# A change to a kernel

A Trainium2 kernel in raw Bass. Each change is traced through the code before it is run; then its result is given, and at the end why.

## The inputs

From the reference program:

~~~python
kernel_name = 'mk_gnn_resnorm_d4_gnn_r64_8f796e'
~~~

The reference program's inputs, by name, type and shape:

~~~text
x: float32 [100000, 32]
src: int32 [25000]
dst: int32 [25000]
edge_attr_3: float32 [25000, 3]
edge_attr_5: float32 [25000, 5]
edge_type_86: int32 [25000]
edge_weight: float32 [25000]
edge_weight1: float32 [25000, 1]
L0_gnn_W: float32 [32, 32]
L0_gnn_b: float32 [32]
L0_gnn_gamma: float32 [32]
L0_gnn_beta: float32 [32]
L1_gnn_weight: float32 [16, 32, 32]
L1_gnn_w_comp: float32 [86, 16]
L1_gnn_self_loop_weight: float32 [32, 32]
L1_gnn_A1_w: float32 [32, 32]
L1_gnn_A1_b: float32 [32]
L1_gnn_A2_w: float32 [32, 32]
L1_gnn_A2_b: float32 [32]
L1_gnn_rel_emb: float32 [86, 32]
L3_gnn_W: float32 [6, 8, 8]
~~~

## The kernel

This version passes the check below. Parts that the changes do not touch are left out, as marked.

~~~python
from contextlib import ExitStack
import concourse.bass as bass
from concourse import mybir
N, E, D = 100000, 25000, 32
BLOCKS, TILES = 4, 7
BLOCK = TILES * 32
CHUNK = BLOCKS * BLOCK
CHUNKS = -(-E // CHUNK)
PAIRS = CHUNKS // 2
PT = 2 * TILES
PAIR = 2 * CHUNK
RING = 2
ROUNDS = PAIRS // RING
# ... lines 14 to 19 left out
BASES, RELS = 16, 86
SH = 9
PLANES = 6 + SH
# ... lines 23 to 26 left out
DSTEPS = 2 * PAIRS
DSTRIDE = (N - 128 * DK) // (DSTEPS - 1)
assert (N - 128 * DK) % (DSTEPS - 1) == 0 and CHUNKS == 2 * RING * ROUNDS and LEFT * STATK == N - STATS * 128 * STATK
# ... lines 30 to 33 left out
CUR, Q1, Q2, CO, QW = 0, 32, 64, 96, 112
def at(n):
    return slice(n, n + 1) if isinstance(n, int) else bass.ds(n, 1)
def whole(t):
    return t[tuple([slice(None)] * len(t.shape))]
def build(nc, x, src, dst, attr3, attr5, etype, ew, ew1, bgb_in, w_gcn, w2, w4, wq, relc, wcat, cg, wt,
# ... lines 40 to 43 left out
    with ctx:
        def sb(name, shape, dt=fp32):
            return ctx.enter_context(nc.sbuf_tensor(name, shape, dt))
        def sem(name):
            return ctx.enter_context(nc.semaphore(name))
        Z = sb("Z", [128, PAIRS, PT, 2 * D])
        P = sb("P", [128, PAIRS, PT, D])
# ... lines 51 to 57 left out
        scal = sb("scal", [128, PLANES, PAIRS, PT])
        srcs, dsts, degree, ends, weight, home = (scal[:, k] for k in range(6))
        dinv = sb("dinv", [128, PAIRS, PT])
        dis = sb("dis", [128, PAIRS, PT])
        endinv = sb("endinv", [128, PAIRS, PT])
        minus = sb("minus", [128, PAIRS, PT])
        norm2 = sb("norm2", [128, PAIRS, PT])
        i_src = sb("i_src", [128, PAIRS, PT], i32)
        i_dst = sb("i_dst", [128, PAIRS, PT], i32)
        i_aug = sb("i_aug", [128, PAIRS, PT], i32)
        i_out = sb("i_out", [128, PAIRS, PT], i32)
        i_ptr = sb("i_ptr", [128, PAIRS, PT], i32)
        i_home = sb("i_home", [128, PAIRS, PT], i32)
        idx2 = sb("idx2", [128, RING, PT], i32)
        trow = sb("trow", [128, PAIRS, PT, 4])
# ... lines 73 to 77 left out
        left = planes[:, 3 * PLANES * BLOCK:3 * PLANES * BLOCK + 7 * PAIRS * PT].rearrange("p (k c t) -> p k c t", k=7, t=PT)
# ... lines 79 to 81 left out
        cgs = wide[0:D, 0:6 * D * SH].rearrange("p (k f n) -> p k f n", k=6, f=D)
        bs2 = wide[0:D, 6 * D * SH:7 * D * SH].rearrange("p (f n) -> p f n", n=SH)
        by_rows = wide[0:ROWS, 7 * D * SH:]
# ... lines 85 to 92 left out
        oh = wide[:, 0:PAIR].rearrange("p (h e) -> p h e", h=2)
        types = wide[:, PAIR:2 * PAIR].bitcast(i32)
        prod = wide[:, 2 * PAIR:2 * PAIR + 4 * D * BASES].rearrange("p (q k n) -> p q k n", q=2, k=2)
        wide2 = sb("wide2", [128, PAIR + PT * (QW + D)])
        stx = wide2[:, 0:2 * STATK * D].rearrange("p (q k f) -> p q k f", q=2, f=D)
        sta = wide2[:, 2 * STATK * D:2 * STATK * (D + AUG)].rearrange("p (q k f) -> p q k f", q=2, f=AUG)
        fx = wide2[:, 0:PAIR].rearrange("p (q e) -> p q e", q=2)
        pz = wide2[:, PAIR:PAIR + PT * 2 * D].rearrange("p (t f) -> p t f", f=2 * D)
        cur = wide2[:, PAIR:PAIR + 2 * PT * D].rearrange("p (q t f) -> p q t f", q=2, f=D)
        qs = wide2[:, PAIR + 2 * PT * D:PAIR + PT * (QW + D)].rearrange("p (t f) -> p t f", f=QW - D)
# ... lines 103 to 116 left out
        ob = sb("ob", [128, PT, D])
        ca = sb("ca", [128, PT, BASES])
# ... lines 119 to 132 left out
        wqs = sb("wqs", [128, QW])
        relcs = sb("relcs", [128, D + BASES])
        wcs = sb("wcs", [128, D * BASES])
        relno = sb("relno", [128, 1])
        wts = sb("wts", [32, 6, D])
        bs = sb("bs", [128, D, SH])
        bank = [ctx.enter_context(nc.psum_tensor(f"bank{i}", [128, 512], fp32)) for i in range(8)]
        G = bank[7][0:32, 0:D + 1]
# ... lines 141 to 150 left out
        staged = each("staged", "D T A R O1 O2 O3 H")
        used = each("used", "A O1 O2 O3")
        stored = each("stored", "B R O1 O2 O3")
        turned = each("turned", "B R H")
        fx_set = each("fx_set", "B R H")
        var_set = each("var_set", "B R O3 H")
        std_set = each("std_set", "B R O3 H")
        gathered = {n: [sem(f"gathered_{n}{j}") for j in range(RING)] for n in "D T A R O1 O2 O3 H".split()}
        scattered = [sem(f"scattered{j}") for j in range(RING)]
        tabled = {n: [sem(f"tabled_{n}{j}") for j in range(RING)] for n in "B R O1 O2 O3".split()}
        (copied_a, gram_set, gram_used, pz_set, bn_out, bn_used, types_in, types_read, q_set, q_out, q_used, dot_set, tanh_set,
         xb_set_r, xb_used_r, xb_set_h, xb_used_h, rows_set) = (sem(n) for n in (
             "copied_a gram_set gram_used pz_set bn_out bn_used types_in types_read q_set q_out q_used dot_set tanh_set "
             "xb_set_r xb_used_r xb_set_h xb_used_h rows_set").split())
# ... lines 165 to 173 left out
        def hold(eng, semaphore, value, passed=None):
            if isinstance(value, int):
                if value > 0:
                    eng.wait_ge(semaphore, value)
            else:
                eng.wait_ge(semaphore, value)
                if passed is not None:
                    eng.sem_inc(passed, 1)
        def last(c):
            return isinstance(c, int) and c >= PAIRS
# ... lines 184 to 187 left out
        turns = ((bank[0], bank[1]), (bank[6], bank[7]))
# ... lines 189 to 191 left out
        def _(sp):
            for t, a in ((idn, ident), (own, own_in), (bown, own_blocks), (relno, relno_in), (wg, w_gcn), (w2s, w2), (w4s, w4), (wqs, wq),
                         (relcs, relc), (wcs, wcat), (cgs, cg), (wts, wt), (bgb, bgb_in.unsqueeze(0).broadcast_to([128, 3, D]))):
# ... lines 195 to 216 left out
            def load_stat(q, n0, parts):
                rows = x[n0:n0 + parts * STATK] if isinstance(n0, int) else x[bass.ds(n0, parts * STATK)]
                sp.dma_start(stx[0:parts, q], rows.rearrange("(p k) f -> p k f", k=STATK)).then_inc(stx_in[q], 16)
            def store_stat(q, n0, parts):
                rows = aug[n0:n0 + parts * STATK] if isinstance(n0, int) else aug[bass.ds(n0, parts * STATK)]
# ... lines 222 to 236 left out
            def store_table(name, table, c, j, rows):
                hold(sp, stored[name], c + 1)
                view = table.rearrange("(c p t) f -> c p t f", p=128, t=PT)[at(c)]
                sp.dma_start(view.rearrange("c p t f -> (c p) t f"), rows).then_inc(tabled[name][j], 16)
            def dense_rows(t, k):
                n = 128 * DK
                v = t[k * DSTRIDE:k * DSTRIDE + n] if isinstance(k, int) else t[bass.ds(k * DSTRIDE, n)]
                return v.rearrange("(p k) f -> p (k f)", k=DK)
            def dense_store(k):
                hold(sp, d_set, k + 1)
                sp.dma_start(dense_rows(out, k), do_).then_inc(d_out, 16)
            def dense_load(k):
                hold(sp, d_y, k)
                sp.dma_start(dx, dense_rows(x, k)).then_inc(d_in, 16)
            def b_round(r):
                for j in range(RING):
                    c = RING * r + j
                    store_table("B", tab_b, c, j, chunk(Z, c, D))
            rounds(sp, b_round)
            def load_types(c):
                n = min(PAIR, E - c * PAIR) if isinstance(c, int) else PAIR
                row = etype[c * PAIR:c * PAIR + n] if isinstance(c, int) else etype[bass.ds(c * PAIR, n)]
                hold(sp, types_read, c)
                sp.dma_start(types[:, 0:n], row.unsqueeze(0).broadcast_to([128, n])).then_inc(types_in, 16)
            def r_round(r):
                for j in range(RING):
                    c = RING * r + j
                    if not last(c + 1):
                        load_types(c + 1)
                    store_table("R", tab_r, c, j, chunk(Z, c, D))
            load_types(0)
            rounds(sp, r_round)
            dense_load(0)
            for name, table, first in (("O1", tab_o1, 0), ("O2", tab_o2, PAIRS)):
                def o_round(r, name=name, table=table, first=first):
                    for j in range(RING):
                        store_table(name, table, RING * r + j, j, ob[:, :, :])
                        k = first + RING * r + j
                        dense_store(k)
                        if not (isinstance(k, int) and k == DSTEPS - 1):
                            dense_load(k + 1)
                rounds(sp, o_round)
            def o3_round(r):
                for j in range(RING):
                    c = RING * r + j
                    store_table("O3", tab_o3, c, j, chunk(Z, c, D))
            rounds(sp, o3_round)
            sp.wait_ge(d_out, 16 * DSTEPS)
        @block.gpsimd
        def _(pool):
            def gather(name, table, rows, c, j, width=D):
                hold(pool, staged[name], c + 1, pool_passed)
                for t in range(PT):
                    nc.gpsimd.indirect_dma_start(
                        slot[:, j, t, 0:width], None, table, bass.IndirectOffsetOnAxis(ap=idx[:, j, t:t + 1], axis=0),
                        bounds_check=rows - 1, oob_is_err=False).then_inc(gathered[name][j], 16)
                if name == "R":
                    for t in range(PT):
                        nc.gpsimd.indirect_dma_start(
                            slot[:, j, t, D:2 * D], None, table, bass.IndirectOffsetOnAxis(ap=idx2[:, j, t:t + 1], axis=0),
                            bounds_check=rows - 1, oob_is_err=False).then_inc(gathered[name][j], 16)
            def gathers(name, table, rows, width=D):
                def body(r):
                    for j in range(RING):
                        gather(name, table, rows, RING * r + j, j, width)
# ... lines 302 to 317 left out
            for name, prev, table in (("R", "B", tab_b), ("O1", "R", tab_r), ("O2", "O1", tab_o1), ("O3", "O2", tab_o2)):
                for q in range(2):
                    pool.wait_ge(tabled[prev][q], 16 * PAIRS // 2)
                gathers(name, table, ROWS * BLOCK)
            for q in range(2):
                pool.wait_ge(tabled["O3"][q], 16 * PAIRS // 2)
            pool.wait_ge(d_out, 16 * DSTEPS)
# ... lines 325 to 330 left out
            def h_round(r):
                for j in range(RING):
                    c = RING * r + j
                    gather("H", tab_o3, ROWS * BLOCK, c, j)
                    if not (isinstance(c, int) and c == 0):
                        scatter(c - 1, (j - 1) % RING)
            rounds(pool, h_round)
            scatter(PAIRS - 1, (PAIRS - 1) % RING)
# ... lines 339 to 341 left out
        def _(act):
# ... lines 343 to 367 left out
            def a_round(r):
                for j in range(RING):
# ... lines 370 to 372 left out
                    if not last(c + RING):
# ... lines 374 to 378 left out
            def root(name, c, n=2 * PT):
                hold(act, var_set[name], c + 1)
                nc.scalar.activation(ystd[:, 0:n], yvar[:, 0:n], ACT.Sqrt, bias=eps[:, 0:1], scale=1.0 / D).then_inc(std_set[name], 1)
            def evacuate(name, c, h, k):
                a, b = turns[h]
                hold(act, turned[name], c + 1)
                copy(fx[0:k, h, 0:512], a[0:k, :])
                copy(fx[0:k, h, 512:CHUNK], b[0:k, 0:CHUNK - 512]).then_inc(fx_set[name], 1)
            act.wait_ge(bn_set, 1)
            def fetch_b(c):
                hold(act, turned["B"], 2 * c)
                copy(pz[:, :, 0:D], chunk(Z, c, 0, D))
                copy(pz[:, :, D:], chunk(P, c, 0, D)).then_inc(pz_set, 1)
                for h in range(2):
                    hold(act, bn_out, 2 * c + h - 1)
                    evacuate("B", 2 * c + h, h, 2 * D)
            fetch_b(0)
            def b_round(r):
                for j in range(RING):
                    c = RING * r + j
                    if not last(c + 1):
                        fetch_b(c + 1)
                    root("B", c)
            rounds(act, b_round)
            act.wait_ge(stored["B"], PAIRS)
            def stage_r(c, j):
                copy(idx2[:, j, :], col(i_home, c))
                stage("R", c, j, Z, i_ptr)
            for c in range(RING):
                stage_r(c, c)
            def fetch_r(c, j):
# ... lines 410 to 417 stand in the diff
                        copy(cur[:, j, TILES * h + lo:TILES * h + hi], q[:, :, 0:D])
                        op = copy(qs[:, TILES * h + lo:TILES * h + hi], q[:, :, D:])
                    op.then_inc(q_out, 1)
                hold(act, dot_set, c + 1)
                nc.scalar.activation(att[:, 1], att[:, 0], ACT.Tanh).then_inc(tanh_set, 1)
            fetch_r(0, 0)
            def r_round(r):
                for j in range(RING):
                    c = RING * r + j
                    if not last(c + RING):
                        hold(act, turned["R"], 2 * c + 2)
                        stage_r(c + RING, j)
                    if not last(c + 1):
                        hold(act, stored["R"], c)
                        fetch_r(c + 1, (j + 1) % RING)
                    root("R", c)
            rounds(act, r_round)
            def dense(k):
                hold(act, d_turned, k + 1)
                hold(act, d_prod, k)
                copy(dxt[:, 0:512], bank[0][:, :])
                copy(dxt[:, 512:1024], bank[1][:, :]).then_inc(d_xt, 1)
                hold(act, d_c1, k + 1)
                nc.scalar.activation(dq, dc, ACT.Square).then_inc(d_q1, 1)
                hold(act, d_v1, k + 1)
                nc.scalar.activation(dstd[:, :], dvar[:, :], ACT.Sqrt, bias=eps[:, 1:2], scale=(1.0 + EPS) / D).then_inc(d_s1, 1)
                hold(act, d_x2, k + 1)
                nc.scalar.activation(dq, dy, ACT.Relu, scale=1.0 - ALPHA).then_inc(d_relu, 1)
                hold(act, d_c2, k + 1)
                nc.scalar.activation(dy, dq, ACT.Square).then_inc(d_q2, 1)
                hold(act, d_v2, k + 1)
                nc.scalar.activation(dstd[:, :], dvar[:, :], ACT.Sqrt, bias=eps[:, 1:2], scale=(1.0 + EPS) / D).then_inc(d_s2, 1)
            for name, prev, rows in (("O1", "R", Z), ("O2", "O1", P), ("O3", "O2", P)):
                act.wait_ge(stored[prev], PAIRS)
                for c in range(RING):
                    stage(name, c, c, rows, i_ptr)
                def o_round(r, name=name, rows=rows):
                    for j in range(RING):
                        c = RING * r + j
                        if not last(c + RING):
                            hold(act, used[name], c + 1)
                            stage(name, c + RING, j, rows, i_ptr)
                        if name == "O3":
                            root(name, c)
                        else:
                            dense((0 if name == "O1" else PAIRS) + c)
                rounds(act, o_round)
            act.wait_ge(stored["O3"], PAIRS)
            for c in range(RING):
                stage("H", c, c, Z, i_ptr)
            def fetch_h(c):
                for h in range(2):
                    hold(act, xb_set_h, TILES * (2 * c + h - 1))
                    evacuate("H", 2 * c + h, h, D)
            fetch_h(0)
            def h_round(r):
                for j in range(RING):
                    c = RING * r + j
# ... lines 476 to 484 stand in the diff
            v = nc.vector
            def settle():
                v.drain()
            v.memset(whole(bs), 0.0)
            for t, value in ((bdst, FAR), (bprev, FAR), (bnext, FAR), (bsrc, 0)):
                v.memset(t[:, :], value)
            for t, value in ((planes[:, 0:2 * PLANES * BLOCK], 0.0), (by_rows[:, 0:12 * BLOCK], 0.0), (brow, 0.0), (zer, 0.0), (ones, 1.0), (eps[:, 0:1], EPS),
                             (eps[:, 1:2], EPS * EPS), (slot, 0.0), (trow, 0.0), (sta, 0.0)):
                v.memset(whole(t), value)
            settle()
            v.memset(bprev[0:1, 0:1], -1)
            v.memset(sta[:, :, :, D:D + 1], 1.0)
            v.memset(sta[:, :, :, D + 2:D + 3], float(NOWHERE))
            settle()
            v.memset(run[:, 0:1], 0.0).then_inc(cleared, 1)
            dve.wait_ge(blocks_in, 16 * 17)
            v.tensor_tensor(bcont, bdst[:, :], bprev[:, :], ALU.is_equal)
            v.tensor_tensor(bp[:, 3], bdst[:, :], bnext[:, :], ALU.not_equal)
            v.tensor_copy(bp[:, 0], bsrc[:, :])
            v.tensor_copy(bp[:, 1], bdst[:, :])
            v.tensor_copy(bp[:, 7:10], raw3.rearrange("p (e k) -> p k e", k=3))
# ... lines 506 to 522 left out
            v.tensor_copy(brow[0:1, 0, 0:ROWS], bank[6][0:1, 0:ROWS])
            v.tensor_copy(brow[0:1, 1, 0:ROWS], bank[6][0:1, 128:128 + ROWS])
            v.tensor_copy(brow[0:1, 3, 0:ROWS], bank[6][0:1, 256:256 + ROWS])
            v.tensor_copy(brow[0:1, 4, 0:ROWS], bank[6][0:1, 384:384 + ROWS])
# ... lines 527 to 532 left out
            v.tensor_copy(bcarry[:, :], bank[6][0:ROWS, 256:258])
# ... lines 534 to 539 left out
            for h in range(2):
                v.tensor_copy(scal[:, :, :, TILES * h:TILES * (h + 1)].rearrange("p k c t -> p k t c"),
                              raw.rearrange("p (k t c) -> p k t c", k=PLANES, t=TILES)[:, :, :, h:CHUNKS:2])
# ... lines 543 to 572 left out
                v.tensor_copy(idx[:, j, :], col(i_dst, c)).then_inc(staged["D"], 1)
            for c in range(RING):
                stage_d(c, c)
            def d_round(r):
                for j in range(RING):
                    c = RING * r + j
                    hold(dve, gathered["D"][j], GATHER * (r + 1))
                    v.tensor_copy(chunk(Z, c, D), slot[:, j, :, 0:D])
                    settle()
                    if not last(c + RING):
                        stage_d(c + RING, j)
            rounds(dve, d_round)
            def t_round(r):
                for j in range(RING):
                    c = RING * r + j
                    hold(dve, gathered["T"][j], GATHER * r)
                    v.tensor_copy(tslot[:, j], trow[:, at(c)].rearrange("p c t f -> p (c t) f"))
                    v.tensor_copy(idx[:, j, :], col(i_aug, c)).then_inc(staged["T"], 1)
            rounds(dve, t_round)
            for k in range(6):
                w_ = over(wts[:, k], SH)
                v.tensor_tensor(bs[0:D] if k == 0 else bs2, cgs[:, k], w_, ALU.mult)
                settle()
                if k:
                    v.tensor_tensor(bs[0:D], bs[0:D], bs2, ALU.add)
# ... lines 598 to 608 stand in the diff
                n = 2 * BLOCKS
                ends_ = through[:, c * n:(c + 1) * n] if isinstance(c, int) else through[:, bass.ds(c * n, n)]
                v.tensor_tensor_scan(run[:, 1:n + 1], ends_, blk[:, :], run[:, 0:1], ALU.mult, ALU.add)
                settle()
                for q in range(BLOCKS):
# ... lines 614 to 625 stand in the diff
            v.memset(gr, 1.0)
            settle()
            dve.wait_ge(masks_in, 16 * (2 * BLOCKS + 1))
            def a_round(r):
                for j in range(RING):
                    c = RING * r + j
                    hold(dve, gathered["A"][j], GATHER * (r + 1))
                    s = slot[:, j]
                    v.tensor_tensor(sw[:, :], col(weight, c), s[:, :, D], ALU.mult)
                    v.tensor_tensor(col(norm2, c), col(weight, c), s[:, :, D + 1], ALU.mult)
                    v.tensor_copy(col(i_ptr, c), s[:, :, D + 2])
                    v.tensor_tensor(msg2[:, :, :], chunk(Z, c, D), over(col(endinv, c)), ALU.mult)
                    settle()
                    v.tensor_tensor(msg[:, :, :], s[:, :, 0:D], over(sw[:, :]), ALU.mult)
                    settle()
                    v.tensor_tensor(msg[:, :, :], msg[:, :, :], msg2[:, :, :], ALU.add).then_inc(used["A"], 1)
                    settle()
                    sum_runs(c)
                    v.tensor_tensor(msg2[:, :, :], agg[:, :, :], over(col(dinv, c)), ALU.mult)
                    settle()
                    v.tensor_copy(chunk(P, c), msg2[:, :, :])
                    hold(dve, gram_used, c)
# ... lines 648 to 657 left out
            v.tensor_scalar(st[:, 0], bank[6][:, 0:D], 1.0 / N, None, ALU.mult)
            v.tensor_tensor(vv[:, :], bank[6][0:32, 64:64 + D], wg[:, :], ALU.mult).then_inc(vv_set, 1)
            dve.wait_ge(square_done, 1)
            v.tensor_scalar(st[:, 1], bank[6][:, 128:128 + D], 1.0 / N, None, ALU.mult)
# ... lines 662 to 686 left out
            v.memset(fx[64:128], 0.0)
            settle()
            v.memset(fx[64:65], 1.0)
# ... lines 690 to 707 left out
            def b_round(r):
                for j in range(RING):
                    c = RING * r + j
                    for h in range(2):
                        hold(dve, bn_out, 2 * c + h + 1)
                        e = slice(h * PT, (h + 1) * PT)
                        v.scalar_tensor_tensor(y[:, e], bank[2 + h][:, 0:PT * D].rearrange("p (n f) -> p n f", f=D), 0.0, pairs(c)[:, e],
# ... lines 715 to 719 left out
            def basis(name, c, j, n, xb_set, xb_used):
                def view(t):
                    return prod[:, t // 2 % 2, :, 0:D * n].rearrange("p k (f n) -> p k f n", n=n)
                def times(t):
                    for t in (t, t + 1):
                        hold(dve, xb_set, PT * c + t + 1)
                        v.tensor_tensor(view(t)[:, t % 2], bank[4 + t % 2][:, 0:D * n].rearrange("p (f n) -> p f n", n=n),
                                        ca[:, t, 0:n].unsqueeze(1).broadcast_to([128, D, n]), ALU.mult).then_inc(xb_used, 1)
# ... lines 728 to 734 left out
            def one_hot(c):
                hold(dve, types_in, 16 * (c + 1))
                hold(dve, q_set, 2 * c)
                for h in range(2):
                    op = v.tensor_scalar(oh[:, h].rearrange("k (t b r) -> k b t r", b=BLOCKS, r=32),
                                         types[:, h * CHUNK:(h + 1) * CHUNK].rearrange("k (b t r) -> k b t r", b=BLOCKS, r=32),
                                         relno[:, 0:1], None, ALU.is_equal)
                op.then_inc(types_read, 1)
            def dots(c):
                hold(dve, q_out, 2 * c + 2)
                v.tensor_tensor(yq[:, 0:PT], qs[:, :, Q1 - D:Q2 - D], qs[:, :, Q2 - D:CO - D], ALU.mult)
# ... lines 746 to 748 left out
                v.tensor_scalar(att[:, 0], att[:, 2], float(D ** -0.5), 0.0, ALU.mult, ALU.max).then_inc(dot_set, 1)
            one_hot(0)
            dots(0)
            v.memset(run[:, 0:1], 0.0)
            settle()
            def r_round(r):
                for j in range(RING):
                    c = RING * r + j
                    hold(dve, tanh_set, c + 1)
                    v.tensor_tensor(ca[:, :, :], qs[:, :, CO - D:], over(att[:, 1], BASES), ALU.mult).then_inc(q_used, 1)
                    settle()
                    if not last(c + 1):
                        one_hot(c + 1)
                    basis("R", c, j, BASES, xb_set_r, xb_used_r)
                    sum_runs(c)
                    v.tensor_tensor(agg[:, :, :], agg[:, :, :], cur[:, j], ALU.add)
                    v.tensor_copy(yh[:, :, 0], chunk(Z, c, 0, D))
                    settle()
                    v.scalar_tensor_tensor(yh[:, :, 1], agg[:, :, :], 0.0, chunk(Z, c, D), ALU.max, ALU.add)
                    settle()
                    if not last(c + 1):
                        dots(c + 1)
# ... lines 771 to 812 stand in the diff
                        if name == "O1":
                            v.tensor_scalar(yq[:, 0:PT], chunk(Z, c, 0, D), 1.0 - ALPHA, 0.0, ALU.mult, ALU.max)
# ... lines 815 to 822 stand in the diff
                        if name == "O3":
                            v.tensor_scalar(msg[:, :, :], msg[:, :, :], 0.0, 1.0, ALU.max, ALU.min)
                            v.tensor_tensor(yh[:, :, 0], chunk(Z, c, 0, D), chunk(P, c), ALU.add)
                            settle()
                            v.tensor_tensor(yh[:, :, 1], chunk(Z, c, D), msg[:, :, :], ALU.add)
                            settle()
                            layer_norm(name, c, pairs(c)).then_inc(stored[name], 1)
                        else:
# ... lines 831 to 839 stand in the diff
                for j in range(RING):
                    c = RING * r + j
                    v.tensor_copy(ca[:, :, 0:SH], scal[:, 6:PLANES, at(c)].rearrange("p k c t -> p (c t) k"))
                    settle()
                    basis("H", c, j, SH, xb_set_h, xb_used_h)
                    sum_runs(c)
                    v.tensor_tensor(y[:, 0:PT], agg[:, :, :], chunk(Z, c, D), ALU.add)
                    if not (isinstance(c, int) and c < RING):
                        hold(dve, scattered[j], GATHER * r)
                    v.tensor_copy(oidx[:, j, :], col(i_out, c))
                    settle()
                    layer_norm("H", c, oslot[:, j], PT).then_inc(rows_set, 1)
                    settle()
            rounds(dve, h_round)
        @block.tensor
        def _(pe):
            t_ = nc.tensor
            pe.wait_ge(consts_in, 16 * 13)
            pe.wait_ge(cleared, 1)
            t_.matmul(G, zer[:, 0:32], zer[:, 0:D + 1], start=True, stop=False)
            pe.wait_ge(ends_scanned, 1)
            t_.transpose(bank[6][0:1, 0:ROWS], bsum[:, BLOCK - 1:BLOCK], idn[0:ROWS, 0:ROWS])
            t_.transpose(bank[6][0:1, 128:128 + ROWS], bpref[:, BLOCK - 1:BLOCK], idn[0:ROWS, 0:ROWS])
            t_.transpose(bank[6][0:1, 256:256 + ROWS], bp[:, 5, 0:1], idn[0:ROWS, 0:ROWS])
            t_.transpose(bank[6][0:1, 384:384 + ROWS], blast[:, 0:1], idn[0:ROWS, 0:ROWS]).then_inc(ends_turned, 1)
            pe.wait_ge(ends_summed, 1)
            t_.matmul(bank[6][0:ROWS, 256:257], brow[0:1, 2, 0:ROWS], ones[0:1, 0:1], start=True, stop=True)
            t_.matmul(bank[6][0:ROWS, 257:258], brow[0:1, 5, 1:ROWS + 1], ones[0:1, 0:1], start=True, stop=True).then_inc(carry_out, 1)
            def stat(k, q, parts):
                hold(pe, sta_set, k + 1)
                for i in range(STATK):
                    op = t_.matmul(G, sta[0:parts, q, i, 0:D], sta[0:parts, q, i, 0:D + 1], start=False, stop=False)
# ... lines 872 to 877 left out
            def a_round(r):
                for j in range(RING):
                    c = RING * r + j
                    hold(pe, gram_set, c + 1)
                    for q in range(2):
                        for t in range(PT):
                            end = isinstance(c, int) and c == PAIRS - 1 and q == 1 and t == PT - 1
                            op = t_.matmul(G, gl[:, q, t, :], gr[:, q, t, :], start=False, stop=end)
                    op.then_inc(gram_used, 1)
            rounds(pe, a_round)
            t_.drain().then_inc(gram_done, 1)
            pe.wait_ge(gram_read, 1)
            t_.matmul(bank[6][:, 0:D], srep[:, :], wg[:, :], start=True, stop=True)
            t_.matmul(bank[6][0:32, 64:64 + D], gram[:, 0:D], wg[:, :], start=True, stop=True).then_inc(mean_done, 1)
            pe.wait_ge(vv_set, 1)
            t_.matmul(bank[6][:, 128:128 + D], ones[0:32, :], vv[:, :], start=True, stop=True).then_inc(square_done, 1)
            def turn(name, rows, h, k):
                for t in range(TILES):
                    b = turns[h][t // 4]
                    op = t_.transpose(b[0:k, 128 * (t % 4):128 * (t % 4) + 128], rows[:, TILES * h + t, 0:k], idn[:, :])
                op.then_inc(turned[name], 1)
            pe.wait_ge(bn_set, 1)
            def b_round(r):
                for j in range(RING):
                    c = RING * r + j
                    hold(pe, pz_set, c + 1)
                    for h in range(2):
                        hold(pe, fx_set["B"], 2 * c + h - 1, pe_passed)
                        turn("B", pz, h, 2 * D)
                    for h in range(2):
                        hold(pe, fx_set["B"], 2 * c + h + 1)
                        hold(pe, bn_used, 2 * c + h - 1)
                        for t in range(TILES):
                            op = t_.matmul(bank[2 + h][:, 2 * D * t:2 * D * (t + 1)], fx[:, h, 128 * t:128 * (t + 1)], w2s[:, :],
# ... lines 912 to 950 stand in the diff
                hold(pe, d_xt, k)
                for g in range(8):
                    op = t_.transpose(bank[g // 4][:, 128 * (g % 4):128 * (g % 4 + 1)], dx[:, 128 * g:128 * (g + 1)], idn[:, :])
                op.then_inc(d_turned, 1)
                hold(pe, d_xt, k + 1)
                hold(pe, d_y, k)
                for h in range(2):
                    t_.matmul(bank[2 + h][:, :], ones[0:1, :], t16[0:1].rearrange("p n f -> p (n f)"), start=True, stop=False)
                for g in range(8):
                    op = t_.matmul(bank[2 + g // 4][:, 128 * (g % 4):128 * (g % 4 + 1)], dxt[:, 128 * g:128 * (g + 1)], w4s[:, :],
                                   start=False, stop=g % 4 == 3)
                op.then_inc(d_prod, 1)
            for first in (0, PAIRS):
                def o_round(r, first=first):
                    for j in range(RING):
                        dense(first + RING * r + j)
                rounds(pe, o_round)
            def turn_h(c, r, j, h):
                hold(pe, gathered["H"][j], GATHER * (r + 1))
                hold(pe, fx_set["H"], 2 * c + h - 1)
                turn("H", slot[:, j], h, D)
            for h in range(2):
                turn_h(0, 0, 0, h)
            def h_round(r):
                for j in range(RING):
# ... lines 976 to 983 stand in the diff
    import math
    import numpy as np
    combos = [(0, 0, 0), (0, 1, 1), (1, 0, 1), (1, 1, 0), (1, 1, 1), (2, 1, 1)]
    def coefficient(j1, m1, j2, m2, j3, m3):
        f = math.factorial
        lo, hi = max(0, j2 - j3 - m1, j1 + m2 - j3), min(j1 + j2 - j3, j1 - m1, j2 + m2)
        pref = (2 * j3 + 1) * f(j3 + j1 - j2) * f(j3 - j1 + j2) * f(j1 + j2 - j3) / f(j1 + j2 + j3 + 1)
        pref *= f(j3 + m3) * f(j3 - m3) * f(j1 - m1) * f(j1 + m1) * f(j2 - m2) * f(j2 + m2)
        return math.sqrt(pref) * sum((-1) ** v / (f(v) * f(j1 + j2 - j3 - v) * f(j1 - m1 - v) * f(j2 + m2 - v) * f(j3 - j2 + m1 + v)
                                                  * f(j3 - j1 - m2 + v)) for v in range(lo, hi + 1))
    def basis(l):
        q = np.zeros((2 * l + 1, 2 * l + 1), complex)
        for m in range(-l, 0):
            q[l + m, l - m], q[l + m, l + m] = 2 ** -0.5, -1j * 2 ** -0.5
        q[l, l] = 1
        for m in range(1, l + 1):
            q[l + m, l + m], q[l + m, l - m] = (-1) ** m * 2 ** -0.5, 1j * (-1) ** m * 2 ** -0.5
        return (-1j) ** l * q
    table = np.zeros((6, D, D, SH), np.float32)
    for n, (l1, l2, l3) in enumerate(combos):
        c = np.zeros((2 * l1 + 1, 2 * l2 + 1, 2 * l3 + 1), complex)
# ... lines 1005 to 1010 left out
        for m in range(8):
            for j in range(2 * l2 + 1):
                for o in range(8):
                    for k in range(2 * l3 + 1):
                        table[n, m if l2 == 0 else 8 + 3 * m + j, o if l3 == 0 else 8 + 3 * o + k, l1 * l1:(l1 + 1) ** 2] = c[:, j, k]
    return table
def kernel(**inputs):
# ... lines 1018 to 1026 left out
    wq = np.zeros((128, QW), np.float32)
# ... lines 1028 to 1030 left out
    wq[32:64, Q2:Q2 + D] = a["L1_gnn_A2_w"].T
    wq[64, Q2:Q2 + D] = a["L1_gnn_A2_b"]
    relc, wcat = np.zeros((128, D + BASES), np.float32), np.zeros((128, D * BASES), np.float32)
    relc[0:RELS, 0:D], relc[0:RELS, D:] = a["L1_gnn_rel_emb"], a["L1_gnn_w_comp"]
    wcat[0:D] = a["L1_gnn_weight"].transpose(1, 2, 0).reshape(D, D * BASES)
# ... lines 1036 to 1038 left out
    p, c, t = np.meshgrid(np.arange(128), np.arange(PAIRS), np.arange(PT), indexing="ij")
    own = (PAIR * c + PT * p + t).astype(np.float32)
    k, t, lane = (v.reshape(-1) for v in np.meshgrid(np.arange(ROWS), np.arange(TILES), np.arange(32), indexing="ij"))
    c, partition = k // BLOCKS, 32 * (k % BLOCKS) + lane
    own_blocks = (PAIR * (c // 2) + PT * partition + TILES * (c % 2) + t).astype(np.float32).reshape(ROWS, BLOCK)
# ... lines 1044 to 1062 left out
~~~

## The check

Each version is built for the chip and then run in the instruction-level simulator with its race detector on. The run must end, and the outputs must be finite and agree with the reference within bounds. A version can fail by a data race, a semaphore race, a deadlock, NaN or inf, wrong values, a read of memory that it has not written, or a refusal by the build. The simulator fills memory that was never written with NaN and refuses most reads of bytes that still belong to an earlier tile.

## Change 1, to the kernel above

~~~diff
--- before.py
+++ after.py
@@ -410,8 +410,8 @@
                 for h in range(2):
                     hold(act, xb_set_r, TILES * (2 * c + h - 1))
                     evacuate("R", 2 * c + h, h, 2 * D)
-                hold(act, q_used, c)
-                for h in range(2):
+                    if h == 0:
+                        hold(act, q_used, c)
                     hold(act, q_set, 2 * c + h + 1)
                     for b, lo, hi in ((bank[2], 0, 4), (bank[3], 4, TILES)):
                         q = b[:, 0:(hi - lo) * QW].rearrange("p (t w) -> p t w", w=QW)
@@ -476,9 +476,9 @@
                     if not last(c + RING):
                         hold(act, turned["H"], 2 * c + 2)
                         stage("H", c + RING, j, Z, i_ptr)
+                    root("H", c, PT)
                     if not last(c + 1):
                         fetch_h(c + 1)
-                    root("H", c, PT)
             rounds(act, h_round)
         @block.vector
         def _(dve):
@@ -598,11 +598,12 @@
                     settle()
             def flat(t):
                 return t[:, :, :].rearrange("p t f -> p (t f)")
-            def sum_runs(c):
+            def sum_in_blocks(c):
                 v.transpose(fm, flat(msg))
                 settle()
                 v.tensor_tensor_scan(fs, two(cont, c), fm, 0.0, ALU.mult, ALU.add)
                 settle()
+            def sum_over_blocks(c):
                 for q in range(BLOCKS):
                     v.tensor_copy(blk[:, q::BLOCKS], fs[32 * q:32 * q + 32, BLOCK - 1::BLOCK])
                 settle()
@@ -614,12 +615,17 @@
                     v.tensor_copy(carry[32 * q:32 * q + 32, :], run[:, q:n:BLOCKS])
                 settle()
                 v.tensor_copy(run[:, 0:1], run[:, n:n + 1])
+            def sum_out(c):
                 for h in range(2):
                     e = slice(h * BLOCK, (h + 1) * BLOCK)
                     v.scalar_tensor_tensor(fo[:, e], two(pref, c)[:, e], carry[:, h:h + 1], fs[:, e], ALU.mult, ALU.add)
                 settle()
                 v.transpose(flat(agg), fo)
                 settle()
+            def sum_runs(c):
+                sum_in_blocks(c)
+                sum_over_blocks(c)
+                sum_out(c)
             def two(t, c):
                 e = t[:, 2 * c:2 * c + 2] if isinstance(c, int) else t[:, bass.ds(2 * c, 2)]
                 return e.rearrange("p c e -> p (c e)")
@@ -771,42 +777,50 @@
                     layer_norm("R", c, pairs(c)).then_inc(stored["R"], 1)
                     settle()
             rounds(dve, r_round)
-            def dense(k):
+            def groups(t):
+                return t.rearrange("p (k f) -> p k f", f=D)
+            def dense_first(k):
                 hold(dve, d_prod, k + 1)
                 v.scalar_tensor_tensor(dy[:, 0:512], bank[2][:, :], 0.0, dx[:, 0:512], ALU.max, ALU.add)
                 v.scalar_tensor_tensor(dy[:, 512:1024], bank[3][:, :], 0.0, dx[:, 512:1024], ALU.max, ALU.add).then_inc(d_y, 1)
                 settle()
-                def groups(t):
-                    return t.rearrange("p (k f) -> p k f", f=D)
                 v.tensor_reduce(dsum[:, :], groups(dy), AX.X, ALU.add)
                 settle()
                 v.scalar_tensor_tensor(groups(dc), over(dsum[:, :]), 1.0 / D, groups(dy), ALU.mult, ALU.subtract).then_inc(d_c1, 1)
+            def dense_spread1(k):
                 hold(dve, d_q1, k + 1)
                 v.tensor_reduce(dvar[:, :], groups(dq), AX.X, ALU.add).then_inc(d_v1, 1)
+            def dense_norm1(k):
                 hold(dve, d_s1, k + 1)
                 v.reciprocal(dr[:, :], dstd[:, :])
                 settle()
                 v.scalar_tensor_tensor(groups(dy), groups(dc), -1.0, over(dr[:, :]), ALU.mult, ALU.mult).then_inc(d_x2, 1)
+            def dense_second(k):
                 hold(dve, d_relu, k + 1)
                 v.scalar_tensor_tensor(dc, dq, 1.0, dy, ALU.min, ALU.add)
                 settle()
                 v.tensor_reduce(dsum[:, :], groups(dc), AX.X, ALU.add)
                 settle()
                 v.scalar_tensor_tensor(groups(dq), over(dsum[:, :]), 1.0 / D, groups(dc), ALU.mult, ALU.subtract).then_inc(d_c2, 1)
+            def dense_spread2(k):
                 hold(dve, d_q2, k + 1)
                 v.tensor_reduce(dvar[:, :], groups(dy), AX.X, ALU.add).then_inc(d_v2, 1)
+            def dense_norm2(k):
                 hold(dve, d_s2, k + 1)
                 v.reciprocal(dr[:, :], dstd[:, :])
                 settle()
                 hold(dve, d_out, 16 * k)
                 v.scalar_tensor_tensor(groups(do_), groups(dq), -1.0, over(dr[:, :]), ALU.mult, ALU.mult).then_inc(d_set, 1)
-                settle()
             for name in ("O1", "O2", "O3"):
                 v.memset(run[:, 0:1], 0.0)
                 settle()
                 def o_round(r, name=name):
                     for j in range(RING):
                         c = RING * r + j
+                        k = (0 if name == "O1" else PAIRS) + c
+                        dense = name != "O3"
+                        if dense:
+                            dense_first(k)
                         hold(dve, gathered[name][j], GATHER * (r + 1))
                         v.tensor_tensor(msg[:, :, :], slot[:, j, :, 0:D], over(col(norm2, c)), ALU.mult).then_inc(used[name], 1)
                         v.tensor_scalar(msg2[:, :, :], chunk(Z, c, D), 1.0 - ALPHA, None, ALU.mult)
@@ -815,8 +829,18 @@
                             settle()
                             v.tensor_scalar(chunk(P, c), yq[:, 0:PT], 1.0, None, ALU.min)
                         settle()
-                        sum_runs(c)
+                        if dense:
+                            dense_spread1(k)
+                        sum_in_blocks(c)
+                        if dense:
+                            dense_norm1(k)
+                        sum_over_blocks(c)
+                        if dense:
+                            dense_second(k)
+                        sum_out(c)
                         v.tensor_tensor(agg[:, :, :], agg[:, :, :], over(col(dis, c)), ALU.mult)
+                        if dense:
+                            dense_spread2(k)
                         settle()
                         v.scalar_tensor_tensor(msg[:, :, :], agg[:, :, :], ALPHA, msg2[:, :, :], ALU.mult, ALU.add)
                         settle()
@@ -831,9 +855,8 @@
                             if not (isinstance(c, int) and c == 0):
                                 hold(dve, tabled[name][(j - 1) % RING], 16 * (r + j))
                             v.tensor_scalar(ob[:, :, :], msg[:, :, :], 0.0, 1.0, ALU.max, ALU.min).then_inc(stored[name], 1)
+                            dense_norm2(k)
                         settle()
-                        if name != "O3":
-                            dense((0 if name == "O1" else PAIRS) + c)
                 rounds(dve, o_round)
             v.memset(run[:, 0:1], 0.0)
             def h_round(r):
@@ -912,39 +935,45 @@
                                            start=True, stop=True)
                         op.then_inc(bn_out, 1)
             rounds(pe, b_round)
-            def products(name, c, h, rhs, n, xb_set, xb_used):
-                for t in range(TILES * h, TILES * (h + 1)):
-                    hold(pe, xb_used, PT * c + t - 1)
-                    t_.matmul(bank[4 + t % 2][:, 0:n], fx[:, h, 128 * (t % TILES):128 * (t % TILES + 1)], rhs,
-                              start=True, stop=True).then_inc(xb_set, 1)
+            def product(c, t, rhs, n, xb_set, xb_used):
+                hold(pe, xb_used, PT * c + t - 1)
+                t_.matmul(bank[4 + t % 2][:, 0:n], fx[:, t // TILES, 128 * (t % TILES):128 * (t % TILES + 1)], rhs,
+                          start=True, stop=True).then_inc(xb_set, 1)
             def turn_r(c, r, j, h):
                 hold(pe, gathered["R"][j], 2 * GATHER * (r + 1), pe_passed)
                 hold(pe, fx_set["R"], 2 * c + h - 1, pe_passed)
                 turn("R", slot[:, j], h, 2 * D)
-            def attend(c, h):
-                hold(pe, fx_set["R"], 2 * c + h + 1)
-                hold(pe, q_out, 2 * c + h)
-                hold(pe, types_read, c + 1)
-                for t in range(TILES):
-                    b = bank[2] if t < 4 else bank[3]
-                    o = QW * (t % 4)
-                    t_.matmul(b[:, o:o + QW], fx[:, h, 128 * t:128 * (t + 1)], wqs[:, :], start=True, stop=False)
-                    op = t_.matmul(b[:, o + Q2:o + QW], oh[:, h, 128 * t:128 * (t + 1)], relcs[:, :], start=False, stop=True)
-                op.then_inc(q_set, 1)
+            def attend(c, h, t):
+                if t == 0:
+                    hold(pe, fx_set["R"], 2 * c + h + 1)
+                    hold(pe, q_out, 2 * c + h)
+                    hold(pe, types_read, c + 1)
+                b = bank[2] if t < 4 else bank[3]
+                o = QW * (t % 4)
+                t_.matmul(b[:, o:o + QW], fx[:, h, 128 * t:128 * (t + 1)], wqs[:, :], start=True, stop=False)
+                op = t_.matmul(b[:, o + Q2:o + QW], oh[:, h, 128 * t:128 * (t + 1)], relcs[:, :], start=False, stop=True)
+                if t == TILES - 1:
+                    op.then_inc(q_set, 1)
             for h in range(2):
                 turn_r(0, 0, 0, h)
             for h in range(2):
-                attend(0, h)
+                for t in range(TILES):
+                    attend(0, h, t)
             def r_round(r):
                 for j in range(RING):
                     c = RING * r + j
-                    for h in range(2):
-                        products("R", c, h, wcs[:, :], D * BASES, xb_set_r, xb_used_r)
-                        if not last(c + 1):
-                            turn_r(c + 1, r + (j + 1) // RING, (j + 1) % RING, h)
+                    for t in range(TILES):
+                        product(c, t, wcs[:, :], D * BASES, xb_set_r, xb_used_r)
                     if not last(c + 1):
                         for h in range(2):
-                            attend(c + 1, h)
+                            turn_r(c + 1, r + (j + 1) // RING, (j + 1) % RING, h)
+                    for t in range(TILES):
+                        product(c, TILES + t, wcs[:, :], D * BASES, xb_set_r, xb_used_r)
+                        if not last(c + 1):
+                            attend(c + 1, 0, t)
+                    if not last(c + 1):
+                        for t in range(TILES):
+                            attend(c + 1, 1, t)
             rounds(pe, r_round)
             def dense(k):
                 hold(pe, d_in, 16 * (k + 1))
@@ -976,8 +1005,10 @@
                     c = RING * r + j
                     for h in range(2):
                         hold(pe, fx_set["H"], 2 * c + h + 1)
-                        products("H", c, h, bs[:, :, :].rearrange("p f n -> p (f n)"), D * SH, xb_set_h, xb_used_h)
-                        if not last(c + 1):
+                        for t in range(TILES * h, TILES * (h + 1)):
+                            product(c, t, bs[:, :, :].rearrange("p f n -> p (f n)"), D * SH, xb_set_h, xb_used_h)
+                    if not last(c + 1):
+                        for h in range(2):
                             turn_h(c + 1, r + (j + 1) // RING, (j + 1) % RING, h)
             rounds(pe, h_round)
 def coupling():
~~~

### Trace

1. The diff, hunk by hunk.
 - ACT `fetch_r`: the two `h` loops become one. It touches `fx_set["R"]`, `q_used`, `q_set`, `q_out`, `cur`, `qs`, banks 2 and 3.
 - ACT `h_round`: `root("H", c, PT)` moves ahead of `fetch_h(c + 1)`. It touches `var_set`, `std_set`, `xb_set_h`, `fx`.
 - DVE `sum_runs` is split into `sum_in_blocks`, `sum_over_blocks`, `sum_out`, with the same lines.
 - DVE `dense(k)` is cut into six functions. The final `settle()` goes.
 - DVE `o_round`: the pieces are placed through the chunk, `dense_first(k)` ahead of the gather wait and of `used[name]`. `dense_norm2(k)` follows `stored[name]`.
 - PE `products`/`attend` become per-tile; `r_round` turns both halves, then mixes products of half 1 with `attend(c + 1, 0, t)`.
 - PE `h_round`: both `turn_h` calls come after all 14 products.

2. Sizes. `BLOCK` = 7*32 = 224, `CHUNK` = 896, `CHUNKS` = ceil(25000/896) = 28, `PAIRS` = 14, `PT` = 14, `RING` = 2. So c runs 0..13, and k runs 0..27 over O1 and O2.

3. `fetch_r`, c = 0. Does the merged loop starve PE? PE turns both halves (`fx_set` holds of -1 and 0 do nothing), then `attend(0, 0, 0)` needs `fx_set["R"]` >= 1, which ACT gives by evacuating h=0. `q_set` becomes 1 at t=6, ACT copies, `q_out` = 1. ACT then evacuates h=1 (`xb_set_r` hold of 0), `fx_set` = 2, and `attend(0, 1, 0)` has `q_out` >= 1. `q_set` = 2 lets ACT finish. `dots(0)` needs `q_out` >= 2. It closes.

4. R rounds, middle trip c = 5. PE runs products 0..6, giving `xb_set_r` = 77, then `turn_r(6, ..)` with `fx_set` >= 11 and 12, both already there. ACT `fetch_r(6)` h=0 needs `xb_set_r` >= 7*11 = 77 and `turned` >= 13. Both come before PE blocks. PE issues product 7, then `attend(6, 0, 0)` waits for `fx_set` >= 13, which follows. It also waits for `q_out` >= 12, from `fetch_r(5)`, and `types_read` >= 7, from `one_hot(6)`, which DVE runs before `basis` and which needs only `q_set` >= 12. Then products 8..13 advance with `xb_used`.
 ACT h=0 waits for `q_used` >= 6, which DVE increments at the head of its trip 5. ACT h=1 needs `xb_set_r` >= 84, reached after product 13, before `attend(6, 1, 0)` asks for `fx_set` >= 14 and `q_out` >= 13. No cycle.

5. R memory. Is `fx[:, 0]` overwritten while products of half 0 read it? The hold of 77 covers them. `fx[:, 1]` is held by 84. Banks 2 and 3 are rewritten for h=1 only after `q_out` >= 13. Product banks 4 and 5 are separate from the attention banks, and each `attend` call issues its start=True and start=False matmuls together, so no other start clears its bits in between. For `cur[:, j]` the `stored["R"]` hold of c stays. In the last trip, c = 13, `last(14)` is true and only products remain. These close.

6. H rounds. Does `root("H", c)` before `fetch_h(c + 1)` block? `var_set["H"]` >= c+1 needs all 14 products of c, which need `fx_set["H"]` up to 2c+2, given by `fetch_h(c)`. Products of c need nothing of c+1. The turns of c+1 need the gather of c+1, staged in trip c-1 or in the prologue, and the scatter of c-1, whose rows DVE has finished. It closes.

7. `sum_runs` split: the three parts in order are the former body. `fs` is kept between `sum_in_blocks` and `sum_out`, and the printed dense pieces write `dy`, `dsum`, `dc`, `dvar`, `dr`, `dq`, `do_`. The lines that define those buffers are left out, so aliasing with `fs`, `msg` or `agg` cannot be settled here.

8. O rounds, first trip, name O1, c = 0, k = 0. The question is who feeds `dense_first(0)`.
 DVE, first in the chunk: `hold(dve, d_prod, k + 1)`, so `d_prod` >= 1. Only afterwards comes `v.tensor_tensor(msg[:, :, :], slot[:, j, :, 0:D], ...).then_inc(used[name], 1)`.
 PE `dense(0)`: `hold(pe, d_in, 16)` is met by `dense_load(0)`, whose `hold(sp, d_y, 0)` does nothing. The eight transposes run and `d_turned` = 1. Then `hold(pe, d_xt, k + 1)` asks for `d_xt` >= 1 before the matmuls that end in `op.then_inc(d_prod, 1)`.
 ACT increments `d_xt` inside its own `dense(k)`: `copy(dxt[:, 512:1024], bank[1][:, :]).then_inc(d_xt, 1)`.

9. What precedes that copy on ACT? The O-phase `o_round` of ACT is in no hunk and reads `if not last(c + RING): hold(act, used[name], c + 1); stage(...)`, followed by `dense(...)`. With c = 0, `last(2)` is false whether c is an int (2 < 14) or a register. ACT therefore waits for `used["O1"]` >= 1 before it reaches `dense(0)`.

10. The ring is: DVE waits for `d_prod` >= 1 from PE; PE waits for `d_xt` >= 1 from ACT; ACT waits for `used["O1"]` >= 1 from DVE, at an instruction behind DVE's own wait.
 Can any engine go round its wait? Each stream runs its waits in program order; the Trainium skill's architecture page gives each engine its own instruction stream, synchronized only through semaphores. `used["O1"]` belongs to O1 alone, so the A-phase increments to `used["A"]` do not help. Among the printed lines `d_xt` rises only in ACT `dense`, and `d_prod` only in PE `dense`. The bank matmul page's ability to pull weight loads ahead lets no MATMUL pass the `d_xt` wait.

11. Was this ring open before? In the removed text, `dense(...)` stood after `sum_runs` and the `stored` increment, so `used["O1"]` = 1 came before DVE waited on `d_prod`. ACT then staged c=2, copied `dxt`, and PE finished. Moving the first wait ahead of `used` closes the ring. The gather is no escape: chunk 0 was staged in the prologue and lands, but DVE has not reached `hold(dve, gathered[name][j], ...)`.

12. Among the remaining waits of the O hunk, were it to run: `dense_spread1` needs `d_q1`, from ACT's Square after `d_c1`; `dense_norm1` needs `d_s1`; `dense_second` needs `d_relu`; each follows in ACT's order. `dense_norm2(k)` has `hold(dve, d_out, 16 * k)`, met by store k-1 on SP. SP's `store_table` then `dense_store` follow `stored` and `d_set` in DVE's order. These add no second ring. The removed trailing `settle()` is followed by one still in the loop.

13. Weighing: the R and H rearrangements close by counts, and the buffer aliasing in step 7 is open. The ring in step 10 is met at the first O1 chunk on every schedule, before any O1 piece of the changed sums runs. The forecast is a hang, with DVE, PE and ACT waiting on `d_prod`, `d_xt` and `used["O1"]`.

Verdict before the run: it deadlocks (chance of passing: 3 in 100).

### Result

The version deadlocked.

~~~text
DeadlockException: Deadlock detected!
simulate(): machine quiescent with 53 timeline(s) still parked — deadlock:
  core 0 I-1929: parked on SemWait { wait: SyncWait { sync_type: semaphore, id: 135, ant_name: Some("staged_O1"), wait_mode: sem_ge_reg, wait_value: None, wait_reg: Some("Pool_tmp_1926") }, receive_overhead_ns: 8 }
  core 0 I-276: parked on SemWait { wait: SyncWait { sync_type: semaphore, id: 145, ant_name: Some("stored_O1"), wait_mode: sem_ge_imm, wait_value: Some(1), wait_reg: None }, receive_overhead_ns: 0 }
  core 0 I-3673: parked on SemWait { wait: SyncWait { sync_type: semaphore, id: 140, ant_name: Some("used_O1"), wait_mode: sem_ge_imm, wait_value: Some(1), wait_reg: None }, receive_overhead_ns: 8 }
  core 0 I-5701: parked on SemWait { wait: SyncWait { sync_type: semaphore, id: 213, ant_name: Some("dense_prod"), wait_mode: sem_ge_imm, wait_value: Some(1), wait_reg: None }, receive_overhead_ns: 7 }
[cut]
~~~

## Trying a fix

Step 10 found this ring: DVE I-5701 is parked on `dense_prod` >= 1 and I-3673 on `used_O1` >= 1; the message is cut before any `d_xt` wait. `dense_first(k)` has to follow the `used` increment, which keeps the interleaving.

~~~diff
--- before.py
+++ after.py
@@ -820,8 +820,8 @@
                         k = (0 if name == "O1" else PAIRS) + c
                         dense = name != "O3"
+                        hold(dve, gathered[name][j], GATHER * (r + 1))
+                        v.tensor_tensor(msg[:, :, :], slot[:, j, :, 0:D], over(col(norm2, c)), ALU.mult).then_inc(used[name], 1)
                         if dense:
                             dense_first(k)
-                        hold(dve, gathered[name][j], GATHER * (r + 1))
-                        v.tensor_tensor(msg[:, :, :], slot[:, j, :, 0:D], over(col(norm2, c)), ALU.mult).then_inc(used[name], 1)
                         v.tensor_scalar(msg2[:, :, :], chunk(Z, c, D), 1.0 - ALPHA, None, ALU.mult)
                         if name == "O1":
~~~

`used_O1` now reaches c + 1 before DVE waits for `d_prod`, so ACT can stage, copy `dxt` and release PE. Later dense waits follow ACT's order, and `stored` precedes the last one. The remaining risk is storage: the dense scratch now lives beside `msg`, `fs`, `agg` and `yq`, and its defining lines are left out. An overlap would give wrong values, as could a hidden fault in the H phase. A pass is likelier than not. Chance of passing: 72 in 100.

The patched version passed the check.

The run confirms the cure: with `dense_first(k)` behind the `used` increment, the O and H rounds end and the outputs agree. The aliasing doubt gives no wrong value in this check; the patched version was not run on a chip. The patch gives up only the start of `dense_first(k)` ahead of the gather wait. Another place is ACT: its two `dxt` copies could precede the `used` hold.

## Why change 1 failed

An increment that another engine's progress depends on must not stand behind a wait that this progress feeds. The rule comes from the code: ACT's `o_round` holds `used[name]` ahead of its `dense`, so in every chunk where ACT makes that hold, each DVE wait that ACT's `dense` feeds, directly or through PE, must come after DVE's increment. Before the change DVE called `dense` at the end of the chunk, behind that increment.

A chip would hang too: the Trainium skill's architecture page has engines synchronise only through semaphores, and its hang page names unsatisfiable waits as a cause.

The trace in hindsight. The forecast of the trace was right. Steps 8 to 11 decided it and hold.

Step 4 is false in "which needs only `q_set` >= 12": `one_hot(6)` also holds `types_in` at 16 * 7 = 112, fed by `load_types(6)`, which SP issues before storing chunk 5. The other counts there (77, 84, 11 to 14) recount correctly.

The deadlock at O1 already settled that the R rounds ended without a hang. The patched version runs the H reordering of step 6 and the later dense waits of step 12 as well, and the check passes with them. Step 7's doubt rested on left-out lines; the pass shows no harm from aliasing in this check, though the lines stay unseen.

To carry over. When a wait is moved earlier on one engine, ahead of an increment it used to follow, check that no engine feeding that wait first waits for that increment; here ACT's `used` hold stood before its `d_xt` copy.
